# A change to a kernel

A Trainium2 kernel in Tile for eight cores. Each change is traced through the code before it is run; then its result is given, and at the end why.

## The inputs

From the reference program:

~~~python
kernel_name = 'mk_cond_resid_d4_seqx_r8_10d49c'
~~~

The reference program's inputs, by name, type and shape, before any split over the cores:

~~~text
x: bfloat16 [128, 32, 128]
cond_8: bfloat16 [128, 8]
L0_cond_skill_gate: bfloat16 [8, 128, 512]
L0_cond_skill_up: bfloat16 [8, 128, 512]
L0_cond_skill_down: bfloat16 [8, 512, 128]
L0_cond_shared_gate: bfloat16 [128, 512]
L0_cond_shared_up: bfloat16 [128, 512]
L0_cond_shared_down: bfloat16 [512, 128]
L1_cond_W_base: bfloat16 [128, 128]
L1_cond_b_base: bfloat16 [128]
L1_cond_As: bfloat16 [8, 16, 128]
L1_cond_Bs: bfloat16 [8, 128, 16]
L2_cond_weight: bfloat16 [8, 128, 128]
L2_cond_mask: bfloat16 [128, 128]
L2_cond_bias: bfloat16 [128]
L3_cond_W_up: bfloat16 [8, 256, 128]
L3_cond_b_up: bfloat16 [8, 256]
L3_cond_W_gate: bfloat16 [8, 256, 128]
L3_cond_b_gate: bfloat16 [8, 256]
L3_cond_W_down: bfloat16 [8, 128, 256]
L3_cond_b_down: bfloat16 [8, 128]
~~~

## The kernel

This version passes the check below.

~~~python
import concourse.bass as bass
from concourse import mybir
BF = mybir.dt.bfloat16
F32 = mybir.dt.float32
AF = mybir.ActivationFunctionType
OP = mybir.AluOpType
AX = mybir.AxisListType
E, G, B = 8, 4, 16
def input_shard_spec():
    a = ("core_a", "core_b", "hbm")
    return {"x": (a, None, None), "cond_8": (a, None)}
def kernel(tc, ins, outs):
    nc = tc.nc
    with tc.sbuf_pool(name="sb", bufs=1) as sb, tc.sbuf_pool(name="wk", bufs=3) as wk, \
            tc.psum_pool(name="pa", bufs=2) as pa, tc.psum_pool(name="pb", bufs=1) as pb:
        body(tc, nc, ins, outs, sb, wk, pa, pb)
def body(tc, nc, ins, outs, sb, wk, pa, pb):
    def T(name, shape, dt=BF):
        return sb.tile(shape, dt, name=name)
    cond = T("cond", [128, B, E])
    nc.sync.dma_start(out=cond[:], in_=ins["cond_8"][:, :].flatten().partition_broadcast(128).rearrange("p (b e) -> p b e", b=B))
    x = T("x", [128, G, 128])
    nc.scalar.dma_start(out=x[:], in_=ins["x"][:, :, :].rearrange("(g b) n d -> (b n) g d", g=G))
    sg, su = T("sg", [128, 512]), T("su", [128, 512])
    sd = T("sd", [128, 4, 128])
    nc.sync.dma_start(out=sg[:], in_=ins["L0_cond_shared_gate"][:, :])
    nc.scalar.dma_start(out=su[:], in_=ins["L0_cond_shared_up"][:, :])
    nc.sync.dma_start(out=sd[:], in_=ins["L0_cond_shared_down"][:, :].rearrange("(p c) d -> p c d", c=4))
    w2, mk = T("w2", [128, 8, 128]), T("mk", [128, 8, 128])
    nc.scalar.dma_start(out=w2[:], in_=ins["L2_cond_weight"][:, :, :].rearrange("g (l o) t -> (g l) o t", l=16))
    for g in range(E):
        (nc.sync if g % 2 else nc.scalar).dma_start(out=mk[16 * g:16 * g + 16], in_=ins["L2_cond_mask"][:, :].rearrange("(l o) t -> l o t", l=16))
    wb, as_, bs = T("wb", [128, 128]), T("as", [128, 128]), T("bs", [128, E, 16])
    nc.scalar.dma_start(out=wb[:], in_=ins["L1_cond_W_base"][:, :])
    nc.scalar.dma_start(out=as_[:], in_=ins["L1_cond_As"][:, :, :].rearrange("e r c -> (e r) c"))
    nc.sync.dma_start(out=bs[:], in_=ins["L1_cond_Bs"][:, :, :].rearrange("e o r -> o e r"))
    bb, b2 = T("bb", [128, 1]), T("b2", [128, 1])
    nc.sync.dma_start(out=bb[:], in_=ins["L1_cond_b_base"][:].unsqueeze(1))
    nc.sync.dma_start(out=b2[:], in_=ins["L2_cond_bias"][:].unsqueeze(1))
    bia = T("bia", [128, 640])
    nc.gpsimd.memset(bia[:], 0.0)
    nc.sync.dma_start(out=bia[0:128:16, 0:256], in_=ins["L3_cond_b_up"][:, :])
    nc.scalar.dma_start(out=bia[0:128:16, 256:512], in_=ins["L3_cond_b_gate"][:, :])
    nc.sync.dma_start(out=bia[0:128:16, 512:640], in_=ins["L3_cond_b_down"][:, :])
    w3u, w3g, w3d = T("w3u", [128, 16, 128]), T("w3g", [128, 16, 128]), T("w3d", [128, 8, 256])
    nc.scalar.dma_start(out=w3u[:], in_=ins["L3_cond_W_up"][:, :, :].rearrange("e (l h) d -> (e l) h d", l=16))
    nc.sync.dma_start(out=w3g[:], in_=ins["L3_cond_W_gate"][:, :, :].rearrange("e (l h) d -> (e l) h d", l=16))
    nc.scalar.dma_start(out=w3d[:], in_=ins["L3_cond_W_down"][:, :, :].rearrange("e (l k) h -> (e l) k h", l=16))
    eg = [T(f"eg{e}", [128, 512]) for e in range(E)]
    eu = [T(f"eu{e}", [128, 512]) for e in range(E)]
    ed = [T(f"ed{e}", [128, 4, 128]) for e in range(E)]
    for e in range(E):
        nc.sync.dma_start(out=eg[e][:], in_=ins["L0_cond_skill_gate"][e])
        nc.scalar.dma_start(out=eu[e][:], in_=ins["L0_cond_skill_up"][e])
        nc.sync.dma_start(out=ed[e][:], in_=ins["L0_cond_skill_down"][e].rearrange("(p c) d -> p c d", c=4))
    ident = T("ident", [128, 128])
    nc.gpsimd.memset(ident[:], 0.0)
    nc.gpsimd.affine_select(out=ident[:], in_=ident[:], compare_op=OP.not_equal, fill=1.0, base=0, pattern=[[-1, 128]], channel_multiplier=1)
    m8, dl = T("m8", [128, E], F32), T("dl", [128, 16], F32)
    nc.vector.tensor_reduce(out=m8[:], in_=ident[:].rearrange("p (e l) -> p e l", e=E), axis=AX.X, op=OP.add)
    nc.vector.tensor_reduce(out=dl[:], in_=ident[:].rearrange("p (e l) -> p l e", e=E), axis=AX.X, op=OP.add)
    rev = T("rev", [128, E], F32)
    nc.gpsimd.iota(rev[:], pattern=[[-1, E]], base=E, channel_multiplier=0, allow_small_or_imprecise_dtypes=True)
    def bc_e(t):
        return t.unsqueeze(2).broadcast_to([128, B, E])
    def bc_b(t):
        return t.unsqueeze(1).broadcast_to([128, B, E])
    tt = nc.vector.tensor_tensor
    def first_max(src, n):
        m, r = T(f"m{n}", [128, B], F32), T(f"r{n}", [128, B], F32)
        c, oh = T(f"c{n}", [128, B, E], F32), T(f"oh{n}", [128, B, E], F32)
        nc.vector.tensor_reduce(out=m[:], in_=src, axis=AX.X, op=OP.max)
        tt(out=c[:], in0=src, in1=bc_e(m[:]), op=OP.is_equal)
        tt(out=c[:], in0=c[:], in1=bc_b(rev[:]), op=OP.mult)
        nc.vector.tensor_reduce(out=r[:], in_=c[:], axis=AX.X, op=OP.max)
        tt(out=oh[:], in0=c[:], in1=bc_e(r[:]), op=OP.is_equal)
        return m, oh
    m1, oh1 = first_max(cond[:], 1)
    l2 = T("l2", [128, B, E], F32)
    nc.vector.scalar_tensor_tensor(out=l2[:], in0=oh1[:], scalar=-3.0e38, in1=cond[:], op0=OP.mult, op1=OP.add)
    m2, oh2 = first_max(l2[:], 2)
    df, th = T("df", [128, B], F32), T("th", [128, B], F32)
    tt(out=df[:], in0=m1[:], in1=m2[:], op=OP.subtract)
    nc.scalar.activation(out=th[:], in_=df[:], func=AF.Tanh, scale=0.5)
    wk1, wk2 = T("wk1", [128, B], F32), T("wk2", [128, B], F32)
    nc.vector.tensor_scalar(out=wk1[:], in0=th[:], scalar1=0.5, scalar2=0.5, op0=OP.mult, op1=OP.add)
    nc.vector.tensor_scalar(out=wk2[:], in0=th[:], scalar1=-0.5, scalar2=0.5, op0=OP.mult, op1=OP.add)
    def to_partition(src, name):
        t, o = T(name + "t", [128, B, E], F32), T(name, [128, B], F32)
        tt(out=t[:], in0=src, in1=bc_b(m8[:]), op=OP.mult)
        nc.vector.tensor_reduce(out=o[:], in_=t[:], axis=AX.X, op=OP.add)
        return o
    yc = to_partition(cond[:], "yc")
    oc = to_partition(oh1[:], "oc")
    def blockdiag(col, name):
        o = T(name, [128, 16, B])
        tt(out=o[:], in0=col[:].unsqueeze(1).broadcast_to([128, 16, B]), in1=dl[:].unsqueeze(2).broadcast_to([128, 16, B]), op=OP.mult)
        return o
    yb = blockdiag(yc, "yb")
    ob = blockdiag(oc, "ob")
    ohtok = T("ohtok", [128, B, 32])
    nc.gpsimd.tensor_copy(out=ohtok[:], in_=oc[:].unsqueeze(2).broadcast_to([128, B, 32]))
    yc2 = T("yc2", [128, B], F32)
    nc.vector.tensor_scalar(out=yc2[:], in0=yc[:], scalar1=2.0, scalar2=None, op0=OP.mult)
    xt = T("xt", [128, 512])
    pxt = pb.tile([128, 512], BF, name="pxt", tag="m")
    for g in range(G):
        nc.tensor.transpose(out=pxt[:, 128 * g:128 * g + 128], in_=x[:, g, :], identity=ident[:])
    nc.scalar.copy(out=xt[:], in_=pxt[:])
    dw = T("dw", [128, B, E], F32)
    tt(out=dw[:], in0=oh1[:], in1=bc_e(wk1[:]), op=OP.mult)
    dw2 = T("dw2", [128, B, E], F32)
    tt(out=dw2[:], in0=oh2[:], in1=bc_e(wk2[:]), op=OP.mult)
    tt(out=dw[:], in0=dw[:], in1=dw2[:], op=OP.add)
    yt = pb.tile([128, 512], F32, name="yt", tag="yt")
    nc.tensor.matmul(out=yt[:], lhsT=ident[:], rhs=xt[:], start=True, stop=False)
    def expert(gw, uw, dwn, xu, last):
        for c in range(4):
            pg = pa.tile([128, 512], F32, name="pg", tag="pg")
            pu = pa.tile([128, 512], F32, name="pu", tag="pu")
            nc.tensor.matmul(out=pg[:], lhsT=gw[:, c::4], rhs=xt[:], start=True, stop=True)
            nc.tensor.matmul(out=pu[:], lhsT=uw[:, c::4], rhs=xu, start=True, stop=True)
            ge = wk.tile([128, 512], BF, name="ge")
            nc.scalar.activation(out=ge[:], in_=pg[:], func=AF.Gelu_apprx_tanh)
            h = wk.tile([128, 512], BF, name="h")
            tt(out=h[:], in0=ge[:], in1=pu[:], op=OP.mult)
            nc.tensor.matmul(out=yt[:], lhsT=dwn[:, c, :], rhs=h[:], start=False, stop=last and c == 3)
    expert(sg, su, sd, xt[:], False)
    nc.gpsimd.tensor_tensor(out=w2[:], in0=w2[:], in1=mk[:], op=OP.mult)
    nc.gpsimd.tensor_tensor(out=wb[:], in0=wb[:], in1=ident[:], op=OP.add)
    m2t = T("m2t", [128, B, 16, 8])
    for q in range(4):
        p = pa.tile([128, 2, 16, B], F32, name="psel", tag="sel")
        for k in range(2):
            o = 2 * q + k
            nc.tensor.matmul(out=p[:, k], lhsT=w2[:, o, :], rhs=yb[:], start=True, stop=False)
            nc.tensor.matmul(out=p[:, k], lhsT=ident[:], rhs=ident[:, o::8].unsqueeze(2).broadcast_to([128, 16, B]), start=False, stop=True)
        nc.vector.tensor_copy(out=m2t[:, :, :, 2 * q:2 * q + 2].rearrange("p b l o -> p o l b"), in_=p[:])
    m2f = m2t[:].rearrange("p b l o -> p (b l o)")
    pt = T("pt", [128, B, 128])
    mt = T("mt", [128, B, 128])
    for q in range(4):
        p = pa.tile([128, 4, 128], F32, name="pp", tag="sel")
        nc.tensor.matmul(out=p[:], lhsT=bs[:].rearrange("p e r -> p (e r)"), rhs=m2f[:, 512 * q:512 * q + 512], start=True, stop=True)
        tt(out=pt[:, 4 * q:4 * q + 4], in0=p[:], in1=yc2[:, 4 * q:4 * q + 4].unsqueeze(2).broadcast_to([128, 4, 128]), op=OP.mult)
        p2 = pa.tile([128, 4, 128], F32, name="pm", tag="sel")
        nc.tensor.matmul(out=p2[:], lhsT=wb[:], rhs=m2f[:, 512 * q:512 * q + 512], start=True, stop=False)
        nc.tensor.matmul(out=p2[:], lhsT=as_[:], rhs=pt[:, 4 * q:4 * q + 4], start=False, stop=True)
        nc.scalar.copy(out=mt[:, 4 * q:4 * q + 4], in_=p2[:])
    pbias = pb.tile([128, B], F32, name="pbias", tag="m")
    for b in range(B):
        nc.tensor.matmul(out=pbias[:, b:b + 1], lhsT=m2t[:, b].rearrange("p l o -> p (l o)"), rhs=bb[:], start=True, stop=True)
    b3 = T("b3", [128, B], F32)
    tt(out=b3[:], in0=pbias[:], in1=b2[:].broadcast_to([128, B]), op=OP.add)
    wut = T("wut", [128, B, 16, 16])
    wgt = T("wgt", [128, B, 16, 16])
    wdt = T("wdt", [128, 2, B, 16, 8])
    for q in range(8):
        for w3, wt, eng in ((w3u, wut, 0), (w3g, wgt, 1)):
            p = pa.tile([128, 2, 16, B], F32, name="psel", tag="sel")
            for k in range(2):
                nc.tensor.matmul(out=p[:, k], lhsT=w3[:, 2 * q + k, :], rhs=ob[:], start=True, stop=True)
            dst = wt[:, :, :, 2 * q:2 * q + 2].rearrange("p b l o -> p o l b")
            if eng:
                nc.vector.tensor_copy(out=dst, in_=p[:])
            else:
                nc.scalar.copy(out=dst, in_=p[:])
    for q in range(8):
        c, k0 = q // 4, 2 * (q % 4)
        p = pa.tile([128, 2, 16, B], F32, name="psel", tag="sel")
        for k in range(2):
            nc.tensor.matmul(out=p[:, k], lhsT=w3d[:, k0 + k, 128 * c:128 * c + 128], rhs=ob[:], start=True, stop=True)
        dst = wdt[:, c, :, :, k0:k0 + 2].rearrange("p b l o -> p o l b")
        if q % 2:
            nc.vector.tensor_scalar(out=dst, in0=p[:], scalar1=0.5, scalar2=None, op0=OP.mult)
        else:
            nc.scalar.mul(out=dst, in_=p[:], mul=0.5)
    for e in range(E):
        xu = wk.tile([128, B, 32], BF, name="xu")
        nc.gpsimd.tensor_tensor(out=xu[:], in0=xt[:].rearrange("p (b n) -> p b n", b=B), in1=dw[:, :, e:e + 1].broadcast_to([128, B, 32]), op=OP.mult)
        expert(eg[e], eu[e], ed[e], xu[:].rearrange("p b n -> p (b n)"), e == E - 1)
    x1 = T("x1", [128, 512])
    every = [T(f"every{g}", [128, 8, 128]) for g in range(G)]
    for g in range(G):
        s = slice(128 * g, 128 * g + 128)
        nc.scalar.copy(out=x1[:, s], in_=yt[:, s])
        px3 = pa.tile([128, 4, 32], F32, name="px3", tag="sel")
        for j in range(4):
            nc.tensor.matmul(out=px3[:, j], lhsT=mt[:, 4 * g + j], rhs=x1[:, 128 * g + 32 * j:128 * g + 32 * j + 32], start=True, stop=True)
        x3 = wk.tile([128, 128], BF, name="x3")
        tt(out=x3[:].rearrange("p (b n) -> p b n", b=4), in0=px3[:], in1=b3[:, 4 * g:4 * g + 4].unsqueeze(2).broadcast_to([128, 4, 32]), op=OP.add)
        pug = pa.tile([128, 4, 128], F32, name="pug", tag="pg")
        for c in range(4):
            nc.tensor.matmul(out=pug[:, c], lhsT=bia[:, 128 * c:128 * c + 128], rhs=ohtok[:, 4 * g:4 * g + 4].rearrange("p b n -> p (b n)"), start=c == 0, stop=False, skip_group_check=True)
        for c in range(4):
            wt = wut if c < 2 else wgt
            for j in range(4):
                b = 4 * g + j
                nc.tensor.matmul(out=pug[:, c, 32 * j:32 * j + 32], lhsT=wt[:, b].rearrange("p l o -> p (l o)")[:, 128 * (c % 2):128 * (c % 2) + 128],
                                 rhs=x3[:, 32 * j:32 * j + 32], start=False, stop=c == 3 and j == 3, skip_group_check=True)
        t3 = wk.tile([128, 2, 128], BF, name="t3")
        nc.scalar.activation(out=t3[:], in_=pug[:, 0:2], func=AF.Tanh, scale=0.5)
        s3 = wk.tile([128, 2, 128], BF, name="s3")
        nc.vector.scalar_tensor_tensor(out=s3[:], in0=t3[:], scalar=1.0, in1=pug[:, 0:2], op0=OP.add, op1=OP.mult)
        h3 = wk.tile([128, 2, 128], BF, name="h3")
        tt(out=h3[:], in0=s3[:], in1=pug[:, 2:4], op=OP.mult)
        po = pa.tile([128, 128], F32, name="po", tag="pu")
        nc.tensor.matmul(out=po[:], lhsT=ohtok[:, 4 * g:4 * g + 4].rearrange("p b n -> p (b n)"), rhs=bia[:, 512:640], start=True, stop=False, skip_group_check=True)
        nc.tensor.matmul(out=po[:], lhsT=x3[:], rhs=ident[:], start=False, stop=False, skip_group_check=True)
        for c in range(2):
            for j in range(4):
                nc.tensor.matmul(out=po[32 * j:32 * j + 32], lhsT=h3[:, c, 32 * j:32 * j + 32], rhs=wdt[:, c, 4 * g + j].rearrange("p l o -> p (l o)"),
                                 start=False, stop=c == 1, skip_group_check=True)
        mine = wk.tile([128, 128], BF, name="mine")
        nc.scalar.copy(out=mine[:], in_=po[:])
        with tc.collective(replica_groups=[list(range(8))], shared_outs=[every[g][:]], sems=1) as cc:
            (recv,) = cc.sems
            cc.remote_dma_broadcast_einops(every[g][:], mine[:], remote_sem=recv, repeat="R p f -> S p R f")
            cc.wait_inc(recv, 16, acquire=[every[g][:]])
        nc.sync.dma_start(out=outs[0][:, :, :].rearrange("(r g b) n d -> g (b n) r d", r=8, g=G)[g], in_=every[g][:])
~~~

## The check

Each version is built for the chip and then run in the instruction-level simulator with its race detector on. The run must end, and the outputs must be finite and agree with the reference within bounds. A version can fail by a data race, a semaphore race, a deadlock, NaN or inf, wrong values, a read of memory that it has not written, or a refusal by the build. The simulator fills memory that was never written with NaN and refuses most reads of bytes that still belong to an earlier tile. Tile gives a tile its slot at its first write; tiles of one tag take their slots in the order in which the code first writes them, while other ready work may be reordered; a deadlock over slots is found when the kernel is built.

## Change 1, to the kernel above

~~~diff
--- before.py
+++ after.py
@@ -1,220 +1,314 @@
 import concourse.bass as bass
 from concourse import mybir
+from concourse.dve_ops import TENSOR_MUL_SAT
 BF = mybir.dt.bfloat16
 F32 = mybir.dt.float32
 AF = mybir.ActivationFunctionType
 OP = mybir.AluOpType
 AX = mybir.AxisListType
+ET = mybir.EngineType
 E, G, B = 8, 4, 16
+A8 = ("core_a", "core_b", "hbm")
 def input_shard_spec():
-    a = ("core_a", "core_b", "hbm")
-    return {"x": (a, None, None), "cond_8": (a, None)}
+    return {"x": (A8, None, None), "cond_8": (A8, None), "L3_cond_W_up": (A8, None, None),
+            "L3_cond_W_gate": (A8, None, None), "L3_cond_W_down": (A8, None, None)}
 def kernel(tc, ins, outs):
     nc = tc.nc
     with tc.sbuf_pool(name="sb", bufs=1) as sb, tc.sbuf_pool(name="wk", bufs=3) as wk, \
-            tc.psum_pool(name="pa", bufs=2) as pa, tc.psum_pool(name="pb", bufs=1) as pb:
-        body(tc, nc, ins, outs, sb, wk, pa, pb)
-def body(tc, nc, ins, outs, sb, wk, pa, pb):
+            tc.psum_pool(name="ps", bufs=1) as ps:
+        with tc.manual_schedule(engines={ET.PE, ET.Activation, ET.DVE, ET.Pool, ET.SP}):
+            body(tc, nc, ins, outs, sb, wk, ps)
+def body(tc, nc, ins, outs, sb, wk, ps):
+    pe, act, dve, pool, sp = nc.tensor, nc.scalar, nc.vector, nc.gpsimd, nc.sync
     def T(name, shape, dt=BF):
         return sb.tile(shape, dt, name=name)
-    cond = T("cond", [128, B, E])
-    nc.sync.dma_start(out=cond[:], in_=ins["cond_8"][:, :].flatten().partition_broadcast(128).rearrange("p (b e) -> p b e", b=B))
-    x = T("x", [128, G, 128])
-    nc.scalar.dma_start(out=x[:], in_=ins["x"][:, :, :].rearrange("(g b) n d -> (b n) g d", g=G))
-    sg, su = T("sg", [128, 512]), T("su", [128, 512])
-    sd = T("sd", [128, 4, 128])
-    nc.sync.dma_start(out=sg[:], in_=ins["L0_cond_shared_gate"][:, :])
-    nc.scalar.dma_start(out=su[:], in_=ins["L0_cond_shared_up"][:, :])
-    nc.sync.dma_start(out=sd[:], in_=ins["L0_cond_shared_down"][:, :].rearrange("(p c) d -> p c d", c=4))
+    def P(name, shape, tag, bufs, dt=F32):
+        return ps.tile(shape, dt, name=name, tag=tag, bufs=bufs)
+    def sel(name, shape, dt=F32):
+        return P(name, shape, "sel", 3, dt)
+    def mm(out, lhsT, rhs, start=True, stop=True, **k):
+        pe.matmul(out=out, lhsT=lhsT, rhs=rhs, start=start, stop=stop, **k)
+    cond = T("cond", [B, E])
+    sp.dma_start(out=cond[:], in_=ins["cond_8"][:, :])
+    x = T("x", [128, 4, 128])
+    sp.dma_start(out=x[:], in_=ins["x"][:, :, :].rearrange("b (q j) d -> (b q) j d", j=4))
+    act.preload_act_table(AF.Gelu_apprx_tanh)
+    wb, as_, bs = T("wb", [128, 128]), T("as", [128, 128]), T("bs", [128, E, 16])
+    act.dma_start(out=wb[:], in_=ins["L1_cond_W_base"][:, :])
+    act.dma_start(out=as_[:], in_=ins["L1_cond_As"][:, :, :].rearrange("e r c -> (e r) c"))
+    act.dma_start(out=bs[:], in_=ins["L1_cond_Bs"][:, :, :].rearrange("e o r -> o e r"))
+    sg, su, sd = T("sg", [128, 512]), T("su", [128, 512]), T("sd", [128, 4, 128])
+    sp.dma_start(out=sg[:], in_=ins["L0_cond_shared_gate"][:, :])
+    sp.dma_start(out=su[:], in_=ins["L0_cond_shared_up"][:, :])
+    sp.dma_start(out=sd[:], in_=ins["L0_cond_shared_down"][:, :].rearrange("(p c) d -> p c d", c=4))
     w2, mk = T("w2", [128, 8, 128]), T("mk", [128, 8, 128])
-    nc.scalar.dma_start(out=w2[:], in_=ins["L2_cond_weight"][:, :, :].rearrange("g (l o) t -> (g l) o t", l=16))
-    for g in range(E):
-        (nc.sync if g % 2 else nc.scalar).dma_start(out=mk[16 * g:16 * g + 16], in_=ins["L2_cond_mask"][:, :].rearrange("(l o) t -> l o t", l=16))
-    wb, as_, bs = T("wb", [128, 128]), T("as", [128, 128]), T("bs", [128, E, 16])
-    nc.scalar.dma_start(out=wb[:], in_=ins["L1_cond_W_base"][:, :])
-    nc.scalar.dma_start(out=as_[:], in_=ins["L1_cond_As"][:, :, :].rearrange("e r c -> (e r) c"))
-    nc.sync.dma_start(out=bs[:], in_=ins["L1_cond_Bs"][:, :, :].rearrange("e o r -> o e r"))
+    sp.dma_start(out=w2[:], in_=ins["L2_cond_weight"][:, :, :].rearrange("g (l o) t -> (g l) o t", l=16))
+    sp.dma_start(out=mk[:], in_=ins["L2_cond_mask"][:, :].rearrange("(l o) t -> l (o t)", l=16).unsqueeze(0).broadcast_to([8, 16, 1024]))
     bb, b2 = T("bb", [128, 1]), T("b2", [128, 1])
-    nc.sync.dma_start(out=bb[:], in_=ins["L1_cond_b_base"][:].unsqueeze(1))
-    nc.sync.dma_start(out=b2[:], in_=ins["L2_cond_bias"][:].unsqueeze(1))
-    bia = T("bia", [128, 640])
-    nc.gpsimd.memset(bia[:], 0.0)
-    nc.sync.dma_start(out=bia[0:128:16, 0:256], in_=ins["L3_cond_b_up"][:, :])
-    nc.scalar.dma_start(out=bia[0:128:16, 256:512], in_=ins["L3_cond_b_gate"][:, :])
-    nc.sync.dma_start(out=bia[0:128:16, 512:640], in_=ins["L3_cond_b_down"][:, :])
-    w3u, w3g, w3d = T("w3u", [128, 16, 128]), T("w3g", [128, 16, 128]), T("w3d", [128, 8, 256])
-    nc.scalar.dma_start(out=w3u[:], in_=ins["L3_cond_W_up"][:, :, :].rearrange("e (l h) d -> (e l) h d", l=16))
-    nc.sync.dma_start(out=w3g[:], in_=ins["L3_cond_W_gate"][:, :, :].rearrange("e (l h) d -> (e l) h d", l=16))
-    nc.scalar.dma_start(out=w3d[:], in_=ins["L3_cond_W_down"][:, :, :].rearrange("e (l k) h -> (e l) k h", l=16))
+    bia = T("bia", [E, 640])
+    w3u, w3g, w3d = T("w3u", [128, 2, 128]), T("w3g", [128, 2, 128]), T("w3d", [128, 256])
+    sp.dma_start(out=w3u[:], in_=ins["L3_cond_W_up"][0].rearrange("(c h) d -> h c d", c=2))
+    sp.dma_start(out=w3g[:], in_=ins["L3_cond_W_gate"][0].rearrange("(c h) d -> h c d", c=2))
+    sp.dma_start(out=w3d[:], in_=ins["L3_cond_W_down"][0])
     eg = [T(f"eg{e}", [128, 512]) for e in range(E)]
     eu = [T(f"eu{e}", [128, 512]) for e in range(E)]
     ed = [T(f"ed{e}", [128, 4, 128]) for e in range(E)]
     for e in range(E):
-        nc.sync.dma_start(out=eg[e][:], in_=ins["L0_cond_skill_gate"][e])
-        nc.scalar.dma_start(out=eu[e][:], in_=ins["L0_cond_skill_up"][e])
-        nc.sync.dma_start(out=ed[e][:], in_=ins["L0_cond_skill_down"][e].rearrange("(p c) d -> p c d", c=4))
-    ident = T("ident", [128, 128])
-    nc.gpsimd.memset(ident[:], 0.0)
-    nc.gpsimd.affine_select(out=ident[:], in_=ident[:], compare_op=OP.not_equal, fill=1.0, base=0, pattern=[[-1, 128]], channel_multiplier=1)
-    m8, dl = T("m8", [128, E], F32), T("dl", [128, 16], F32)
-    nc.vector.tensor_reduce(out=m8[:], in_=ident[:].rearrange("p (e l) -> p e l", e=E), axis=AX.X, op=OP.add)
-    nc.vector.tensor_reduce(out=dl[:], in_=ident[:].rearrange("p (e l) -> p l e", e=E), axis=AX.X, op=OP.add)
-    rev = T("rev", [128, E], F32)
-    nc.gpsimd.iota(rev[:], pattern=[[-1, E]], base=E, channel_multiplier=0, allow_small_or_imprecise_dtypes=True)
-    def bc_e(t):
-        return t.unsqueeze(2).broadcast_to([128, B, E])
-    def bc_b(t):
-        return t.unsqueeze(1).broadcast_to([128, B, E])
-    tt = nc.vector.tensor_tensor
-    def first_max(src, n):
-        m, r = T(f"m{n}", [128, B], F32), T(f"r{n}", [128, B], F32)
-        c, oh = T(f"c{n}", [128, B, E], F32), T(f"oh{n}", [128, B, E], F32)
-        nc.vector.tensor_reduce(out=m[:], in_=src, axis=AX.X, op=OP.max)
-        tt(out=c[:], in0=src, in1=bc_e(m[:]), op=OP.is_equal)
-        tt(out=c[:], in0=c[:], in1=bc_b(rev[:]), op=OP.mult)
-        nc.vector.tensor_reduce(out=r[:], in_=c[:], axis=AX.X, op=OP.max)
-        tt(out=oh[:], in0=c[:], in1=bc_e(r[:]), op=OP.is_equal)
-        return m, oh
-    m1, oh1 = first_max(cond[:], 1)
-    l2 = T("l2", [128, B, E], F32)
-    nc.vector.scalar_tensor_tensor(out=l2[:], in0=oh1[:], scalar=-3.0e38, in1=cond[:], op0=OP.mult, op1=OP.add)
-    m2, oh2 = first_max(l2[:], 2)
-    df, th = T("df", [128, B], F32), T("th", [128, B], F32)
-    tt(out=df[:], in0=m1[:], in1=m2[:], op=OP.subtract)
-    nc.scalar.activation(out=th[:], in_=df[:], func=AF.Tanh, scale=0.5)
-    wk1, wk2 = T("wk1", [128, B], F32), T("wk2", [128, B], F32)
-    nc.vector.tensor_scalar(out=wk1[:], in0=th[:], scalar1=0.5, scalar2=0.5, op0=OP.mult, op1=OP.add)
-    nc.vector.tensor_scalar(out=wk2[:], in0=th[:], scalar1=-0.5, scalar2=0.5, op0=OP.mult, op1=OP.add)
-    def to_partition(src, name):
-        t, o = T(name + "t", [128, B, E], F32), T(name, [128, B], F32)
-        tt(out=t[:], in0=src, in1=bc_b(m8[:]), op=OP.mult)
-        nc.vector.tensor_reduce(out=o[:], in_=t[:], axis=AX.X, op=OP.add)
-        return o
-    yc = to_partition(cond[:], "yc")
-    oc = to_partition(oh1[:], "oc")
-    def blockdiag(col, name):
-        o = T(name, [128, 16, B])
-        tt(out=o[:], in0=col[:].unsqueeze(1).broadcast_to([128, 16, B]), in1=dl[:].unsqueeze(2).broadcast_to([128, 16, B]), op=OP.mult)
-        return o
-    yb = blockdiag(yc, "yb")
-    ob = blockdiag(oc, "ob")
-    ohtok = T("ohtok", [128, B, 32])
-    nc.gpsimd.tensor_copy(out=ohtok[:], in_=oc[:].unsqueeze(2).broadcast_to([128, B, 32]))
+        sp.dma_start(out=eg[e][:], in_=ins["L0_cond_skill_gate"][e])
+        sp.dma_start(out=eu[e][:], in_=ins["L0_cond_skill_up"][e])
+        sp.dma_start(out=ed[e][:], in_=ins["L0_cond_skill_down"][e].rearrange("(p c) d -> p c d", c=4))
+    every3 = T("wall", [128, 8, 768])
+    every = [T(f"every{g}", [64, 8, 256]) for g in range(G)]
+    cctx = tc.collective(replica_groups=[list(range(8))], shared_outs=[every3[:]] + [t[:] for t in every], sems=5)
+    cc = cctx.__enter__()
+    ident, identf = T("ident", [128, 128]), T("identf", [B, B], F32)
+    pool.memset(ident[:], 0.0)
+    pool.affine_select(out=ident[:], in_=ident[:], compare_op=OP.not_equal, fill=1.0, base=0, pattern=[[-1, 128]], channel_multiplier=1)
+    tri = T("tri", [B, B])
+    pool.memset(tri[:], 32.0)
+    pool.affine_select(out=tri[:], in_=tri[:], compare_op=OP.is_ge, fill=0.0, base=0, pattern=[[1, B]], channel_multiplier=-1)
+    iot = T("iot", [B, E], F32)
+    pool.iota(iot[:], pattern=[[1, E]], base=0, channel_multiplier=0, allow_small_or_imprecise_dtypes=True)
+    base = T("base", [1, E])
+    pool.iota(base[:], pattern=[[512, E]], base=-32, channel_multiplier=0, allow_small_or_imprecise_dtypes=True)
+    one, c32 = T("one", [1, B]), T("c32", [B, 1])
+    pool.memset(one[:], 1.0)
+    pool.memset(c32[:], 32.0)
+    id768 = T("id768", [B, B], F32)
+    pool.tensor_scalar(out=id768[:], in0=ident[0:B, 0:B], scalar1=768.0, scalar2=None, op0=OP.mult)
+    pool.tensor_copy(out=identf[:], in_=ident[0:B, 0:B])
+    xs = T("xs", [128, E, 512])
+    pool.memset(xs[:, :, 0:32], 0.0)
+    pool.dma_start(out=bb[:], in_=ins["L1_cond_b_base"][:].unsqueeze(1))
+    pool.dma_start(out=b2[:], in_=ins["L2_cond_bias"][:].unsqueeze(1))
+    pool.dma_start(out=bia[:, 0:256], in_=ins["L3_cond_b_up"][:, :])
+    pool.dma_start(out=bia[:, 256:512], in_=ins["L3_cond_b_gate"][:, :])
+    pool.dma_start(out=bia[:, 512:640], in_=ins["L3_cond_b_down"][:, :])
+    dl = T("dl", [128, 16], F32)
+    dve.tensor_reduce(out=dl[:], in_=ident[:].rearrange("p (e l) -> p l e", e=E), axis=AX.X, op=OP.add)
+    mx, mi = T("mx", [B, E]), T("mi", [B, E], mybir.dt.uint32)
+    dve.max(out=mx[:], in_=cond[:])
+    dve.max_index(out=mi[:], in_max=mx[:], in_values=cond[:])
+    df, th, w12 = T("df", [B, 1], F32), T("th", [B, 1], F32), T("w12", [B, 2], F32)
+    dve.tensor_tensor(out=df[:], in0=mx[:, 0:1], in1=mx[:, 1:2], op=OP.subtract)
+    mif = T("mif", [B, 2], F32)
+    dve.tensor_copy(out=mif[:], in_=mi[:, 0:2])
+    act.activation(out=th[:], in_=df[:], func=AF.Tanh, scale=0.5)
+    oh = T("oh", [B, 2, E])
+    dve.tensor_tensor(out=oh[:], in0=iot[:].unsqueeze(1).broadcast_to([B, 2, E]), in1=mif[:].unsqueeze(2).broadcast_to([B, 2, E]), op=OP.is_equal)
+    i16 = ident[0:B, 0:B]
+    pyc = sel("pyc", [128, B])
+    crep = T("crep", [B, E, 16])
+    pool.tensor_copy(out=crep[:], in_=cond[:].unsqueeze(2).broadcast_to([B, E, 16]))
+    mm(pyc[:], crep[:].rearrange("b e l -> b (e l)"), i16)
+    pcum = sel("pcum", [B, E])
+    mm(pcum[:], one[:], base[:], stop=False)
+    mm(pcum[:], tri[:], oh[:, 0], start=False, stop=False)
+    mm(pcum[:], tri[:], oh[:, 1], start=False)
+    posf, junk = T("posf", [B, 2], F32), T("junk", [B, 2, E], F32)
+    for k in range(2):
+        dve.scalar_tensor_tensor(out=junk[:, k], in0=pcum[:], scalar=1.0, in1=oh[:, k], op0=OP.mult, op1=OP.mult, accum_out=posf[:, k:k + 1])
+    prow = sel("prow", [1, 56])
+    mm(prow[:, 40:56], mif[:, 0:1], id768[:])
+    mm(prow[:, 32:40], c32[:], oh[:, 0], stop=False)
+    mm(prow[:, 32:40], c32[:], oh[:, 1], start=False)
+    for k in range(2):
+        mm(prow[:, B * k:B * k + B], posf[:, k:k + 1], identf[:])
+    idx = T("idx", [1, 56], mybir.dt.int32)
+    dve.tensor_copy(out=idx[:, 0:32], in_=prow[:, 0:32])
+    dve.tensor_scalar(out=idx[:, 32:40], in0=prow[:, 32:40], scalar1=32.0, scalar2=None, op0=OP.max)
+    dve.tensor_copy(out=idx[:, 40:56], in_=prow[:, 40:56])
+    def regs(engine, lo, hi, top):
+        return nc.values_load_multi_w_load_instructions(idx[0:1, lo:hi], engines=[engine], min_val=0, max_val=top,
+                                                        skip_runtime_bounds_check_because="slots and counts are computed above and bounded by 8 regions of 512 columns")[1]
+    xt = T("xt", [128, 512])
+    pxt = P("pxt", [128, 4, 128], "px3", 1, BF)
+    for j in range(4):
+        pe.transpose(out=pxt[:, j], in_=x[:, j, :], identity=ident[:])
+    act.copy(out=xt[:].rearrange("p (q j) -> p j q", j=4), in_=pxt[:])
+    posv = regs(ET.DVE, 0, 32, 4064)
+    xsf = xs[:].rearrange("p e n -> p (e n)")
+    for k in range(2):
+        for b in range(B):
+            dve.tensor_copy(out=xsf[:, bass.ds(posv[B * k + b], 32)], in_=xt[:, 32 * b:32 * b + 32])
+    shp, moved = {}, {}
+    for nm, et, eng in (("pe", ET.PE, pe), ("act", ET.Activation, act), ("dve", ET.DVE, dve)):
+        n = regs(et, 32, 40, 512)
+        shp[nm] = [eng.shape_register(e) for e in range(E)]
+        moved[nm] = [eng.move_shape(shp[nm][4 * h:4 * h + 4], [[(1, v)] for v in n[4 * h:4 * h + 4]]) for h in range(2)]
+    pos0 = regs(ET.PE, 0, 16, 4064)
+    dve.tensor_scalar(out=w12[:, 0:1], in0=th[:], scalar1=0.5, scalar2=0.5, op0=OP.mult, op1=OP.add)
+    dve.tensor_scalar(out=w12[:, 1:2], in0=th[:], scalar1=-0.5, scalar2=0.5, op0=OP.mult, op1=OP.add)
+    yb = T("yb", [128, 16, B])
+    dve.tensor_tensor(out=yb[:], in0=pyc[:].unsqueeze(1).broadcast_to([128, 16, B]), in1=dl[:].unsqueeze(2).broadcast_to([128, 16, B]), op=OP.mult)
     yc2 = T("yc2", [128, B], F32)
-    nc.vector.tensor_scalar(out=yc2[:], in0=yc[:], scalar1=2.0, scalar2=None, op0=OP.mult)
-    xt = T("xt", [128, 512])
-    pxt = pb.tile([128, 512], BF, name="pxt", tag="m")
-    for g in range(G):
-        nc.tensor.transpose(out=pxt[:, 128 * g:128 * g + 128], in_=x[:, g, :], identity=ident[:])
-    nc.scalar.copy(out=xt[:], in_=pxt[:])
-    dw = T("dw", [128, B, E], F32)
-    tt(out=dw[:], in0=oh1[:], in1=bc_e(wk1[:]), op=OP.mult)
-    dw2 = T("dw2", [128, B, E], F32)
-    tt(out=dw2[:], in0=oh2[:], in1=bc_e(wk2[:]), op=OP.mult)
-    tt(out=dw[:], in0=dw[:], in1=dw2[:], op=OP.add)
-    yt = pb.tile([128, 512], F32, name="yt", tag="yt")
-    nc.tensor.matmul(out=yt[:], lhsT=ident[:], rhs=xt[:], start=True, stop=False)
-    def expert(gw, uw, dwn, xu, last):
-        for c in range(4):
-            pg = pa.tile([128, 512], F32, name="pg", tag="pg")
-            pu = pa.tile([128, 512], F32, name="pu", tag="pu")
-            nc.tensor.matmul(out=pg[:], lhsT=gw[:, c::4], rhs=xt[:], start=True, stop=True)
-            nc.tensor.matmul(out=pu[:], lhsT=uw[:, c::4], rhs=xu, start=True, stop=True)
-            ge = wk.tile([128, 512], BF, name="ge")
-            nc.scalar.activation(out=ge[:], in_=pg[:], func=AF.Gelu_apprx_tanh)
-            h = wk.tile([128, 512], BF, name="h")
-            tt(out=h[:], in0=ge[:], in1=pu[:], op=OP.mult)
-            nc.tensor.matmul(out=yt[:], lhsT=dwn[:, c, :], rhs=h[:], start=False, stop=last and c == 3)
-    expert(sg, su, sd, xt[:], False)
-    nc.gpsimd.tensor_tensor(out=w2[:], in0=w2[:], in1=mk[:], op=OP.mult)
-    nc.gpsimd.tensor_tensor(out=wb[:], in0=wb[:], in1=ident[:], op=OP.add)
-    m2t = T("m2t", [128, B, 16, 8])
-    for q in range(4):
-        p = pa.tile([128, 2, 16, B], F32, name="psel", tag="sel")
+    act.mul(out=yc2[:], in_=pyc[:], mul=2.0)
+    pool.tensor_tensor(out=w2[:], in0=w2[:], in1=mk[:], op=OP.mult)
+    pool.tensor_tensor(out=wb[:], in0=wb[:], in1=ident[:], op=OP.add)
+    yt = P("yt", [128, 512], "px3", 1)
+    mm(yt[:], ident[:], xt[:], stop=False)
+    hsh = []
+    for c in range(4):
+        pg, pu = P("pg", [128, 512], "pg", 2), P("pu", [128, 512], "pu", 2)
+        mm(pg[:], sg[:, c::4], xt[:])
+        mm(pu[:], su[:, c::4], xt[:])
+        ge = wk.tile([128, 512], BF, name="ge")
+        act.activation(out=ge[:], in_=pg[:], func=AF.Gelu_apprx_tanh)
+        h = wk.tile([128, 512], BF, name="h")
+        dve.tensor_tensor(out=h[:], in0=ge[:], in1=pu[:], op=OP.mult)
+        hsh.append(h)
+        if c:
+            mm(yt[:], sd[:, c - 1, :], hsh[c - 1][:], start=False, stop=False)
+    pw = sel("pw", [128, 2, B])
+    for k in range(2):
+        mm(pw[:, k], w12[:, k:k + 1].broadcast_to([B, 128]), identf[:])
+    wk12 = T("wk12", [128, 2, B], F32)
+    act.copy(out=wk12[:], in_=pw[:])
+    poh = sel("poh", [E, B])
+    mm(poh[:], oh[:, 0], i16)
+    ohtok = T("ohtok", [E, B, 32])
+    act.copy(out=ohtok[:], in_=poh[:].unsqueeze(2).broadcast_to([E, B, 32]))
+    mm(yt[:], sd[:, 3, :], hsh[3][:], start=False, stop=True)
+    xb = T("xb", [128, 512])
+    act.copy(out=xb[:], in_=yt[:])
+    mine3 = T("mine3", [128, 768])
+    p3 = sel("p3", [128, 6, 128], BF)
+    for c in range(2):
+        pe.transpose(out=p3[:, c], in_=w3u[:, c], identity=ident[:])
+        pe.transpose(out=p3[:, 2 + c], in_=w3g[:, c], identity=ident[:])
+        pe.transpose(out=p3[:, 4 + c], in_=w3d[:, 128 * c:128 * c + 128], identity=ident[:])
+    act.copy(out=mine3[:, 0:512], in_=p3[:, 0:4])
+    act.mul(out=mine3[:, 512:768], in_=p3[:, 4:6], mul=0.5)
+    cc.remote_dma_broadcast_einops(every3[:], mine3[:], remote_sem=cc.sems[4], repeat="R p f -> S p R f")
+    m2t, pt = T("m2t", [128, B, 16, 8]), T("pt", [128, B, 128])
+    mt, mtw = T("mt", [128, B, 128]), T("mtw", [128, 2, B, 128])
+    m2f = m2t[:].rearrange("p b l o -> p (b l o)")
+    def m2_piece(q):
+        p = sel("psel", [128, 2, 16, B])
         for k in range(2):
             o = 2 * q + k
-            nc.tensor.matmul(out=p[:, k], lhsT=w2[:, o, :], rhs=yb[:], start=True, stop=False)
-            nc.tensor.matmul(out=p[:, k], lhsT=ident[:], rhs=ident[:, o::8].unsqueeze(2).broadcast_to([128, 16, B]), start=False, stop=True)
-        nc.vector.tensor_copy(out=m2t[:, :, :, 2 * q:2 * q + 2].rearrange("p b l o -> p o l b"), in_=p[:])
-    m2f = m2t[:].rearrange("p b l o -> p (b l o)")
-    pt = T("pt", [128, B, 128])
-    mt = T("mt", [128, B, 128])
+            mm(p[:, k], w2[:, o, :], yb[:], stop=False)
+            mm(p[:, k], ident[:], ident[:, o::8].unsqueeze(2).broadcast_to([128, 16, B]), start=False)
+        act.copy(out=m2t[:, :, :, 2 * q:2 * q + 2].rearrange("p b l o -> p o l b"), in_=p[:])
+    def pt_piece(q):
+        p = sel("pp", [128, 4, 128])
+        mm(p[:], bs[:].rearrange("p e r -> p (e r)"), m2f[:, 512 * q:512 * q + 512])
+        dve.tensor_tensor(out=pt[:, 4 * q:4 * q + 4], in0=p[:], in1=yc2[:, 4 * q:4 * q + 4].unsqueeze(2).broadcast_to([128, 4, 128]), op=OP.mult)
+    def mt_piece(q):
+        p = sel("pm", [128, 4, 128])
+        mm(p[:], wb[:], m2f[:, 512 * q:512 * q + 512], stop=False)
+        mm(p[:], as_[:], pt[:, 4 * q:4 * q + 4], start=False)
+        act.copy(out=mt[:, 4 * q:4 * q + 4], in_=p[:])
+        for k in range(2):
+            pool.tensor_tensor(out=mtw[:, k, 4 * q:4 * q + 4], in0=mt[:, 4 * q:4 * q + 4], in1=wk12[:, k, 4 * q:4 * q + 4].unsqueeze(2).broadcast_to([128, 4, 128]), op=OP.mult)
+    px = {}
+    def px_piece(q):
+        if q == 0:
+            px[0] = P("px3", [128, B, 32], "px3", 1)
+            mm(px[0][:], ident[:], b2[:].broadcast_to([128, 512]), stop=False, skip_group_check=True)
+        for b in range(4 * q, 4 * q + 4):
+            mm(px[0][:, b], m2t[:, b].rearrange("p l o -> p (l o)"), bb[:].broadcast_to([128, 32]), start=False, stop=False, skip_group_check=True)
+            mm(px[0][:, b], mt[:, b], xb[:, 32 * b:32 * b + 32], start=False, stop=False, skip_group_check=True)
+    fill = {1: [lambda: m2_piece(0)], 2: [lambda: m2_piece(1)], 3: [lambda: m2_piece(2)], 5: [lambda: m2_piece(3)]}
     for q in range(4):
-        p = pa.tile([128, 4, 128], F32, name="pp", tag="sel")
-        nc.tensor.matmul(out=p[:], lhsT=bs[:].rearrange("p e r -> p (e r)"), rhs=m2f[:, 512 * q:512 * q + 512], start=True, stop=True)
-        tt(out=pt[:, 4 * q:4 * q + 4], in0=p[:], in1=yc2[:, 4 * q:4 * q + 4].unsqueeze(2).broadcast_to([128, 4, 128]), op=OP.mult)
-        p2 = pa.tile([128, 4, 128], F32, name="pm", tag="sel")
-        nc.tensor.matmul(out=p2[:], lhsT=wb[:], rhs=m2f[:, 512 * q:512 * q + 512], start=True, stop=False)
-        nc.tensor.matmul(out=p2[:], lhsT=as_[:], rhs=pt[:, 4 * q:4 * q + 4], start=False, stop=True)
-        nc.scalar.copy(out=mt[:, 4 * q:4 * q + 4], in_=p2[:])
-    pbias = pb.tile([128, B], F32, name="pbias", tag="m")
+        fill[7 + 2 * q] = [lambda q=q: pt_piece(q)]
+        fill[8 + 2 * q] = [lambda q=q: mt_piece(q)]
+        fill[16 + q] = [lambda q=q: px_piece(q)]
+    ys = T("ys", [128, E * 512])
+    hx, py = {}, {}
+    def down(i):
+        e, c = divmod(i, 4)
+        r = shp["pe"][e]
+        if c == 0:
+            py[e] = sel("py", [128, 512])
+        mm(py[e][:].shape_from_register(r), ed[e][:, c, :], hx.pop(i)[:].shape_from_register(r), start=c == 0, stop=c == 3)
+        if c == 3:
+            a = shp["act"][e]
+            act.activation(out=ys[:, 512 * e:512 * e + 512].shape_from_register(a), in_=py[e][:].shape_from_register(a), func=AF.Copy)
+    LAG = 3
+    for i in range(4 * E):
+        e, c = divmod(i, 4)
+        r, a, d = shp["pe"][e], shp["act"][e], shp["dve"][e]
+        pg, pu = P("pg", [128, 512], "pg", 2), P("pu", [128, 512], "pu", 2)
+        xe = xs[:, e].shape_from_register(r)
+        mm(pg[:].shape_from_register(r), eg[e][:, c::4], xe)
+        mm(pu[:].shape_from_register(r), eu[e][:, c::4], xe)
+        ge = wk.tile([128, 512], BF, name="ge")
+        act.activation(out=ge[:].shape_from_register(a), in_=pg[:].shape_from_register(a), func=AF.Gelu_apprx_tanh)
+        h = wk.tile([128, 512], BF, name="hx", bufs=8)
+        dve.custom_op(TENSOR_MUL_SAT, out=h[:].shape_from_register(d), in0=ge[:].shape_from_register(d),
+                      in1=pu[:].shape_from_register(d), s0=3.3e38, s1=-3.3e38)
+        hx[i] = h
+        if i >= LAG:
+            down(i - LAG)
+        for f in fill.get(i, []):
+            f()
+    for i in range(4 * E - LAG, 4 * E):
+        down(i)
+    cc.wait_inc(cc.sems[4], 16, acquire=[every3[:]])
+    e3 = every3[:].rearrange("p r f -> p (r f)")
+    ws = [T(f"ws{b}", [128, 6, 128]) for b in range(B)]
+    ev, ep = regs(ET.DVE, 40, 56, 5376), regs(ET.Pool, 40, 56, 5376)
     for b in range(B):
-        nc.tensor.matmul(out=pbias[:, b:b + 1], lhsT=m2t[:, b].rearrange("p l o -> p (l o)"), rhs=bb[:], start=True, stop=True)
-    b3 = T("b3", [128, B], F32)
-    tt(out=b3[:], in0=pbias[:], in1=b2[:].broadcast_to([128, B]), op=OP.add)
-    wut = T("wut", [128, B, 16, 16])
-    wgt = T("wgt", [128, B, 16, 16])
-    wdt = T("wdt", [128, 2, B, 16, 8])
-    for q in range(8):
-        for w3, wt, eng in ((w3u, wut, 0), (w3g, wgt, 1)):
-            p = pa.tile([128, 2, 16, B], F32, name="psel", tag="sel")
-            for k in range(2):
-                nc.tensor.matmul(out=p[:, k], lhsT=w3[:, 2 * q + k, :], rhs=ob[:], start=True, stop=True)
-            dst = wt[:, :, :, 2 * q:2 * q + 2].rearrange("p b l o -> p o l b")
-            if eng:
-                nc.vector.tensor_copy(out=dst, in_=p[:])
-            else:
-                nc.scalar.copy(out=dst, in_=p[:])
-    for q in range(8):
-        c, k0 = q // 4, 2 * (q % 4)
-        p = pa.tile([128, 2, 16, B], F32, name="psel", tag="sel")
-        for k in range(2):
-            nc.tensor.matmul(out=p[:, k], lhsT=w3d[:, k0 + k, 128 * c:128 * c + 128], rhs=ob[:], start=True, stop=True)
-        dst = wdt[:, c, :, :, k0:k0 + 2].rearrange("p b l o -> p o l b")
-        if q % 2:
-            nc.vector.tensor_scalar(out=dst, in0=p[:], scalar1=0.5, scalar2=None, op0=OP.mult)
+        if b % 4 == 3:
+            pool.tensor_copy(out=ws[b][:].rearrange("p c f -> p (c f)"), in_=e3[:, bass.ds(ep[b], 768)])
         else:
-            nc.scalar.mul(out=dst, in_=p[:], mul=0.5)
-    for e in range(E):
-        xu = wk.tile([128, B, 32], BF, name="xu")
-        nc.gpsimd.tensor_tensor(out=xu[:], in0=xt[:].rearrange("p (b n) -> p b n", b=B), in1=dw[:, :, e:e + 1].broadcast_to([128, B, 32]), op=OP.mult)
-        expert(eg[e], eu[e], ed[e], xu[:].rearrange("p b n -> p (b n)"), e == E - 1)
-    x1 = T("x1", [128, 512])
-    every = [T(f"every{g}", [128, 8, 128]) for g in range(G)]
+            dve.tensor_copy(out=ws[b][:].rearrange("p c f -> p (c f)"), in_=e3[:, bass.ds(ev[b], 768)])
+    z, x3, pug, s3, h3 = T("z", [128, B, 32]), {}, {}, {}, {}
+    def ohg(g):
+        return ohtok[:, 4 * g:4 * g + 4].rearrange("p b n -> p (b n)")
+    def st_x(g):
+        for b in range(4 * g, 4 * g + 4):
+            dve.tensor_copy(out=z[:, b], in_=ys[:, bass.ds(posv[B + b], 32)])
+        for b in range(4 * g, 4 * g + 4):
+            mm(px[0][:, b], mtw[:, 0, b], ys[:, bass.ds(pos0[b], 32)], start=False, stop=False, skip_group_check=True)
+        for b in range(4 * g, 4 * g + 4):
+            mm(px[0][:, b], mtw[:, 1, b], z[:, b], start=False, stop=b == 15, skip_group_check=True)
+        x3[g] = T(f"x3_{g}", [128, 128])
+        act.copy(out=x3[g][:], in_=px[0][:, 4 * g:4 * g + 4])
+    def st_up(g):
+        pug[g] = P("pug", [128, 4, 128], "pg", 2)
+        for c in range(4):
+            mm(pug[g][:, c], bia[:, 128 * c:128 * c + 128], ohg(g), start=c == 0, stop=False, skip_group_check=True)
+        for c in range(4):
+            for j in range(4):
+                mm(pug[g][:, c, 32 * j:32 * j + 32], ws[4 * g + j][:, c], x3[g][:, 32 * j:32 * j + 32], start=False, stop=c == 3 and j == 3, skip_group_check=True)
+        t3 = wk.tile([128, 2, 128], BF, name="t3")
+        act.activation(out=t3[:], in_=pug[g][:, 0:2], func=AF.Tanh, scale=0.5)
+        s3 = wk.tile([128, 2, 128], BF, name="s3")
+        dve.scalar_tensor_tensor(out=s3[:], in0=t3[:], scalar=1.0, in1=pug[g][:, 0:2], op0=OP.add, op1=OP.mult)
+        h3[g] = wk.tile([128, 2, 128], BF, name="h3")
+        dve.tensor_tensor(out=h3[g][:], in0=s3[:], in1=pug[g][:, 2:4], op=OP.mult)
+    def st_down(g):
+        pd = sel("pd", [128, 128])
+        for j in range(4):
+            for c in range(2):
+                mm(pd[:, 32 * j:32 * j + 32], ws[4 * g + j][:, 4 + c], h3[g][:, c, 32 * j:32 * j + 32], start=j == 0 and c == 0, stop=j == 3 and c == 1, skip_group_check=True)
+        od = wk.tile([128, 128], BF, name="od")
+        act.copy(out=od[:], in_=pd[:])
+        pf = P("pf", [64, 2, 128], "pu", 2)
+        for t in range(2):
+            mm(pf[:, t], x3[g][:, t::2], ident[:], start=t == 0, stop=False, skip_group_check=True)
+            mm(pf[:, t], ohg(g)[:, t::2], bia[:, 512:640], start=False, stop=False, skip_group_check=True)
+        for t in range(2):
+            mm(pf[:, t], od[:, t::2], ident[:], start=False, stop=t == 1, skip_group_check=True)
+        mine = wk.tile([64, 256], BF, name="mine")
+        act.copy(out=mine[:], in_=pf[:])
+        cc.remote_dma_broadcast_einops(every[g][:], mine[:], remote_sem=cc.sems[g], repeat="R p f -> S p R f")
+    st_x(0)
+    st_x(1)
+    st_up(0)
+    st_x(2)
+    st_up(1)
+    st_down(0)
+    st_x(3)
+    st_up(2)
+    st_down(1)
+    st_up(3)
+    st_down(2)
+    st_down(3)
     for g in range(G):
-        s = slice(128 * g, 128 * g + 128)
-        nc.scalar.copy(out=x1[:, s], in_=yt[:, s])
-        px3 = pa.tile([128, 4, 32], F32, name="px3", tag="sel")
-        for j in range(4):
-            nc.tensor.matmul(out=px3[:, j], lhsT=mt[:, 4 * g + j], rhs=x1[:, 128 * g + 32 * j:128 * g + 32 * j + 32], start=True, stop=True)
-        x3 = wk.tile([128, 128], BF, name="x3")
-        tt(out=x3[:].rearrange("p (b n) -> p b n", b=4), in0=px3[:], in1=b3[:, 4 * g:4 * g + 4].unsqueeze(2).broadcast_to([128, 4, 32]), op=OP.add)
-        pug = pa.tile([128, 4, 128], F32, name="pug", tag="pg")
-        for c in range(4):
-            nc.tensor.matmul(out=pug[:, c], lhsT=bia[:, 128 * c:128 * c + 128], rhs=ohtok[:, 4 * g:4 * g + 4].rearrange("p b n -> p (b n)"), start=c == 0, stop=False, skip_group_check=True)
-        for c in range(4):
-            wt = wut if c < 2 else wgt
-            for j in range(4):
-                b = 4 * g + j
-                nc.tensor.matmul(out=pug[:, c, 32 * j:32 * j + 32], lhsT=wt[:, b].rearrange("p l o -> p (l o)")[:, 128 * (c % 2):128 * (c % 2) + 128],
-                                 rhs=x3[:, 32 * j:32 * j + 32], start=False, stop=c == 3 and j == 3, skip_group_check=True)
-        t3 = wk.tile([128, 2, 128], BF, name="t3")
-        nc.scalar.activation(out=t3[:], in_=pug[:, 0:2], func=AF.Tanh, scale=0.5)
-        s3 = wk.tile([128, 2, 128], BF, name="s3")
-        nc.vector.scalar_tensor_tensor(out=s3[:], in0=t3[:], scalar=1.0, in1=pug[:, 0:2], op0=OP.add, op1=OP.mult)
-        h3 = wk.tile([128, 2, 128], BF, name="h3")
-        tt(out=h3[:], in0=s3[:], in1=pug[:, 2:4], op=OP.mult)
-        po = pa.tile([128, 128], F32, name="po", tag="pu")
-        nc.tensor.matmul(out=po[:], lhsT=ohtok[:, 4 * g:4 * g + 4].rearrange("p b n -> p (b n)"), rhs=bia[:, 512:640], start=True, stop=False, skip_group_check=True)
-        nc.tensor.matmul(out=po[:], lhsT=x3[:], rhs=ident[:], start=False, stop=False, skip_group_check=True)
-        for c in range(2):
-            for j in range(4):
-                nc.tensor.matmul(out=po[32 * j:32 * j + 32], lhsT=h3[:, c, 32 * j:32 * j + 32], rhs=wdt[:, c, 4 * g + j].rearrange("p l o -> p (l o)"),
-                                 start=False, stop=c == 1, skip_group_check=True)
-        mine = wk.tile([128, 128], BF, name="mine")
-        nc.scalar.copy(out=mine[:], in_=po[:])
-        with tc.collective(replica_groups=[list(range(8))], shared_outs=[every[g][:]], sems=1) as cc:
-            (recv,) = cc.sems
-            cc.remote_dma_broadcast_einops(every[g][:], mine[:], remote_sem=recv, repeat="R p f -> S p R f")
-            cc.wait_inc(recv, 16, acquire=[every[g][:]])
-        nc.sync.dma_start(out=outs[0][:, :, :].rearrange("(r g b) n d -> g (b n) r d", r=8, g=G)[g], in_=every[g][:])
+        cc.wait_inc(cc.sems[g], 16, acquire=[every[g][:]])
+    cctx.__exit__(None, None, None)
+    for g in range(G):
+        sp.dma_start(out=outs[0][:, :, :].rearrange("(r g b) (n t) d -> g (b n) r (t d)", r=8, g=G, t=2)[g], in_=every[g][:])
~~~

### Trace

1. The hunks, in order.
 - Header: imports `TENSOR_MUL_SAT`; the shard spec adds the three L3 weights.
 - Pools: one PSUM pool with tags sel (3), px3 (1), pg (2), pu (2); every engine is under `manual_schedule`.
 - Loads: `cond` is now `[16, 8]`, `x` is `(b q) j d`, `mk` is one DMA, L3 weights are one expert per core.
 - Collective: one, opened early, with five semaphores over `wall` and `every0..3`.
 - Routing: `max`/`max_index`, one-hots, slot positions, `idx [1,56]`, registers.
 - Experts: run over gathered columns `xs`, with shape registers, into `ys`.
 - L1/L2: pieces interleaved through `fill`; `px[0]` accumulates in one bank.
 - L3: `ws[b]` copied out of `wall`; stages st_x, st_up, st_down; output tiles are `[64, 8, 256]`.

2. PSUM space. Tags give 3+1+2+2 = 8 banks. The largest tiles are `[128,512]` F32 = 2048 bytes; `p3` is 6·128·2 = 1536 bytes. All fit. SBUF: experts 24 KiB, wall 12, every 16, ws 24, xs and ys 16, mtw 8, m2t/pt/mt 12, plus small tiles and wk: far below 208 KiB.

3. Input layout. `x` partition is 8b+q, n = 4q+j, so token 32b+n = 4(8b+q)+j. `pxt[:, j]` holds column 8b+q, and the copy writes `xt` through `"p (q j) -> p j q"`, that is column 4(8b+q)+j. Correct.

4. Slot positions. `base` is 512e-32, at most 3552 = 111·32, exact in bf16. `tri[k,i]` keeps 32 where i-k ≥ 0, so `pcum[i,e]` = 512e-32+32·(inclusive count over both choices). A first user gets 512e; the sixteenth gets 512e+480; the last is 4064, and 4064+32 = 4096 is the width of `xsf`. A token's two choices are different experts, so no slot is used twice. `posf` is the sum of `pcum` times the one-hot, with one PSUM input, which the Trainium skill's PSUM page allows for VectorE.

5. `prow` start flags. Columns 40:56 start and stop; 32:40 start, then accumulate at once; then 0:16 and 16:32 start. The PSUM page says a start clears the bank's bits, not its data. No other start falls between the two matmuls of 32:40, so the sum is whole. `id768` gives 768·index ≤ 5376, and 5376+768 = 6144 = 8·768, the width of `e3`.

6. Does an expert with no token read unwritten columns? `idx[32:40]` is `max(32·count, 32)`, and `pool.memset(xs[:, :, 0:32], 0.0)` covers that case. Count 2 gives 64 columns, both copied by DVE. Count 16 gives 512, the full region. `hx`, `pg`, `pu` and `py` are written and read at the same count, and `ys` is written at it, though on different engines' shape registers; all of those load the same `idx`. `ys` is later read only at slots that real tokens own. Closed.

7. Sel slots and PE order. `pyc`, `pcum`, `prow` fill three slots; `pw` needs one back, and the readers `yb`, `yc2`, `posf` all precede it in the code. In the expert loop `py[1]` starts at i=7 (`down(4)`) and closes at i=10 (`down(7)`). Between them come `pp` (7), `pm` (8), `pp` (9). Would a strict rotation hand the second `pp` the slot of `py[1]`, whose last matmul is later on PE? Slots are taken from a free pool at the first write, so the two already released by DVE and ACT serve. No cycle is visible. m2 pieces are at i = 1, 2, 3, 5, all before `pt_piece(0)` at 7, which needs all o. `mt_piece(3)` at 14 precedes `px_piece(0)` at 16.

8. Other tags. px3: `pxt` is read into `xt` before `yt`; `yt` is read into `xb` before `px[0]` at i=16. Tag h has 3 slots for four `hsh`: `hsh[3]` takes the slot of `hsh[0]`, whose matmul is issued at c=1. hx has 8 slots against a lag of 3. `h3` of stage 3 follows `st_down(1)`, so `h3[0]` is free.

9. `px[0]` accumulation. The first matmul covers all 512 columns with `b2` and sets their bits; the rest add `m2·bb`, `mt·xb`, `mtw0·y1`, `mtw1·y2`. That equals the old b3 plus mt·x1, with the routing weight moved from the up input to `mtw`, linear in the same way. `px[0]` is read into `x3[0]` while the bank's group is still open; the page says hardware allows a synchronised read mid-group, every matmul into `px[0]` has `skip_group_check=True`, and Tile orders the ACT read against the next PE write in that bank. `yt` holds x plus the shared expert.

10. `down` and `custom_op`. `in0` is `ge` in SBUF, `in1` is `pu` in PSUM, so there is one PSUM tensor; the bounds ±3.3e38 do not bite on finite data and stay under the bf16 maximum. The program behind `TENSOR_MUL_SAT` and the encoding of the shape register are not in the printed lines; the Trainium skill does not say.

11. L3 exchange. Core r holds expert r; `mine3` carries up c0,c1, gate c0,c1, and 0.5·down c0,c1, each transposed to contraction-first. `every3[:, r]` is expert r, and `ws[b]` takes 768·argmax. `cc.wait_inc(cc.sems[4], 16, acquire=[every3[:]])` precedes the copies. Each core sends its weights before it waits for `cc.sems[4]`, so this exchange makes no cross-core cycle. Each destination has its own semaphore, so no wait can be met by another's increments.

12. pug, pd, pf start flags. One start per bank at the first matmul; later column blocks find clear bits and overwrite, then add. `pf[:, t]` takes tokens t::2, giving partition 16j+n' and free (t d), which matches `"g (b n) r (t d)"`. Bias `ohg` has 8 rows against `bia [8, 640]`. Correct.

13. `mine` has 3 slots and four users inside one collective. The fourth ACT copy reuses the bytes that the first broadcast reads. The send is a traced instruction reading `mine`, so the slot's release waits on it. How the builder learns of the local send's end is not printed.

14. `mk` DMA: destination `[128,8,128]`, source `[8,16,1024]`, equal counts in the same order (g l)(o t); matmuls in the earlier version already mix `[128,4,128]` with `[128,512]`. Whether `dma_start` takes the different grouping is unprinted. DVE holds up to 32+8, later 16+16 needed registers; no limit is printed.

15. Weighing. No race, cycle, unwritten read or wrong index came out. What remains is builder acceptance (steps 10, 13, 14). The riskiest new access is the count-shaped read of `xs`, closed by the memset of the first 32 columns with `max(…, 32)`. The forecast is a pass.

Verdict before the run: it passes the check (chance of passing: 73 in 100).

### Result

The version passed the check.

## Why change 1 passed

A near version deadlocked:

~~~text
concourse.bass_interp.DeadlockException: Deadlock detected!
Tile every3_187 (needed by I-189, InstRemoteDMABroadcastHostgenTriggerAnt from kernel.py::63) is waiting for a slot of tag 'every3' (without tag= or offset=, a tile's tag is its name) of pool 'sb' (bufs=1); all of that tag's slots are held by every3_183.
If the tiles on a line above must be live at the same time, raise bufs= for their tag or give some of them another tag.
Core 0, ins I-190, InstRegisterAlu from kernel.py::63 deadlocked waiting for instruction I-189, InstRemoteDMABroadcastHostgenTriggerAnt from kernel.py::63 to start in instruction I-190
[cut]
~~~

From that version to this one:

~~~diff
--- before.py
+++ after.py
@@ -58,5 +58,5 @@
         sp.dma_start(out=eu[e][:], in_=ins["L0_cond_skill_up"][e])
         sp.dma_start(out=ed[e][:], in_=ins["L0_cond_skill_down"][e].rearrange("(p c) d -> p c d", c=4))
-    every3 = T("every3", [128, 8, 768])
+    every3 = T("wall", [128, 8, 768])
     every = [T(f"every{g}", [64, 8, 256]) for g in range(G)]
     cctx = tc.collective(replica_groups=[list(range(8))], shared_outs=[every3[:]] + [t[:] for t in every], sems=5)
~~~

The easiest break is the pool tag of the gather buffer. Pool `sb` has bufs=1, and a tile without `tag=` or `offset=` takes its name as its tag. The loop names four buffers `every0` to `every3` through `T(f"every{g}", [64, 8, 256])`. In the near version the weight gather buffer was also `T("every3", [128, 8, 768])`, so two tiles shared one slot.

The message says this directly: `every3_187` is "waiting for a slot of tag 'every3'", held by `every3_183`, and the waiter is a remote-broadcast trigger from kernel.py::63, which is the line `cc = cctx.__enter__()`. The numbers fit the order of creation: `every3_183` is the weight buffer, and `every3_187`, four tiles later, is the last output buffer. Both are in `shared_outs` of the one collective, so the second already needs its slot where the collective opens. The first cannot have been released by then, because the copies into `ws` that read it come far later in the code.

`every3 = T("wall", [128, 8, 768])` gives the weight buffer its own tag, so all five shared buffers have slots at once. The Python variable is still `every3`; only the name string counts. The rule, tag equals name and one tag shares `bufs` slots, comes from the message. The two versions differ in that one line.

The trace in hindsight. The forecast was right, but the deciding place was not examined: step 2 sums space and step 11 uses `every3`, and neither asks whether `wall` and `every3` are distinct tags in `sb`.

Step 7 holds, but it does not count out its own question about "the second `pp` the slot of `py[1]`". Counting sel tiles from i=7 (`py[1]`, `pp`, `pm`, `pp`), a strict rotation of three does give that slot; but `py[1]` ends at i=10 by `down(7)`, after the second `pp` at i=9, so the free pool is what the step leans on, a guess the build bears out.

Steps 10, 13 and 14 rested on unprinted builder behaviour; the pass settles that build and simulator accept them, nothing about the chip.

To carry over. When a change adds a tile to a bufs=1 pool whose tags default to names, compare its name string with every generated name such as `f"every{g}"`, above all for buffers that one collective shares.
